# A change to a kernel

A Trainium2 kernel in raw Bass. Each change is traced through the code before it is run; then its result is given, and at the end why.

## The inputs

From the reference program:

~~~python
kernel_name = 'mk_early_fusion_d1_tok_img512_r4_22b54b'
~~~

The reference program's inputs, by name, type and shape:

~~~text
x: float32 [8, 3, 112, 112]
txt: float32 [8, 128, 128]
L0_tok_W_patch: float32 [768, 128]
L0_tok_b_patch: float32 [128]
L0_tok_pos_embed: float32 [1, 49, 128]
L0_tok_W_coord: float32 [128, 8]
L0_tok_b_coord: float32 [8]
L0_tok_W_spinor: float32 [128, 4]
L0_tok_b_spinor: float32 [4]
L0_tok_W_embed: float32 [8, 128]
L0_tok_b_embed: float32 [128]
L0_tok_ln_gamma: float32 [128]
L0_tok_ln_beta: float32 [128]
L0_tok_W_out: float32 [128, 128]
L0_tok_b_out: float32 [128]
L0_attn_W_qkv: float32 [128, 384]
L0_attn_b_qkv: float32 [384]
L0_attn_W_out: float32 [128, 128]
L0_attn_b_out: float32 [128]
L0_attn_decay_logits: float32 [8]
L0_attn_ln_g: float32 [128]
L0_attn_ln_b: float32 [128]
L0_ffn_attn_w: float32 [128, 1]
L0_ffn_attn_b: float32 [1]
L0_ffn_gate_w: float32 [128, 8]
L0_ffn_gate_b: float32 [8]
L0_ffn_w1: float32 [8, 128, 512]
L0_ffn_b1: float32 [8, 512]
L0_ffn_w2: float32 [8, 512, 128]
L0_ffn_b2: float32 [8, 128]
~~~

## The kernel

This version passes the check below. Parts that the changes do not touch are left out, as marked.

~~~python
from contextlib import ExitStack
import numpy as np
import concourse.bass as bass
from concourse import mybir
F32 = mybir.dt.float32
BF16 = mybir.dt.bfloat16
I32 = mybir.dt.int32
U32 = mybir.dt.uint32
ALU = mybir.AluOpType
ACT = mybir.ActivationFunctionType
AX_X = mybir.AxisListType.X
BATCH, CHANNELS, IMAGE, PATCH = 8, 3, 112, 16
GRID = IMAGE // PATCH
PATCHES = GRID * GRID
PATCH_DIM = CHANNELS * PATCH * PATCH
PATCH_CHUNKS = PATCH_DIM // 128
TEXT = 128
D = 128
COORDS, SPINOR = 8, 4
SPINOR_AT = 32
SEQ = PATCHES + TEXT
COLS = BATCH * SEQ
TOK_COLS = BATCH * PATCHES
TOK_HALF = TOK_COLS // 2
HEADS = 8
HEAD = D // HEADS
EXPERTS, HIDDEN, TOP = 8, 512, 2
HID_CHUNKS = HIDDEN // 128
EPS = 1e-5
PER = 2
GROUPS = BATCH // PER
GC = PER * SEQ
BANK = 512
LO = 128
HI = SEQ - LO
PAIR_COLS = 2 * SEQ + 2 * HI
UNITS = BATCH * TOP
WARM_UPS = 10
LATE_GROUPS = (1, 2, 3)
TEXT_A, TEXT_B, IMG_A, IMG_B = range(4)
SET_COLS = (BATCH // 2 * TEXT, BATCH // 2 * TEXT, TOK_HALF, TOK_HALF)
SET_AT = [sum(SET_COLS[:n]) for n in range(5)]
MATS = [("center", D), ("ones_mean", D), ("coord_spinor", D), ("pos", PATCHES), ("embed", D), ("spinor_sum", D),
# ... lines 44 to 46 left out
VECS = ["b_patch", "b_coord_spinor", "b_embed", "tok_gamma", "tok_beta", "b_tok_out", "b_q", "b_k", "b_attn_out",
        "decay", "attn_gamma", "attn_beta", "pool_w", "pool_b"]
EARLY = 6
AT = {}
for _name, _n in MATS[:EARLY] + [(_v, 1) for _v in VECS] + MATS[EARLY:]:
    AT[_name] = (sum(n for _, n in AT.values()), _n)
PARAM_COLS = sum(n for _, n in AT.values())
EARLY_COLS = AT[MATS[EARLY][0]][0]
W1_AT, W2_AT, B1_AT, B2_AT = 0, HIDDEN, 2 * HIDDEN, 2 * HIDDEN + HID_CHUNKS
EXPERT_COLS = B2_AT + 1
def build(nc, patches, text, w_patch, params, experts, out):
    ctx = ExitStack()
    with ctx:
        def sb(name, shape, dt=F32):
            return ctx.enter_context(nc.sbuf_tensor(name, shape, dt))
        def sem(name):
            return ctx.enter_context(nc.semaphore(name))
# ... lines 64 to 97 left out
        eps_col = sb("eps_col", [128, 2])
        euler = sb("euler", [PER, EXPERTS])
        v_all = [sb(f"v_all{p}", [128, 2 * HEADS, 2 * HEAD]) for p in range(2)]
        s_all = [sb(f"s_all{p}", [128, HEADS // 2, PAIR_COLS]) for p in range(2)]
# ... lines 102 to 113 left out
        pooled = sb("pooled", [128, BATCH])
        gl = sb("gl", [PER, GROUPS, 5, EXPERTS])
        gate_idx = sb("gate_idx", [PER, GROUPS, EXPERTS], U32)
        gate_cat = sb("gate_cat", [PER, GROUPS, 2, TOP])
        gate_rows = sb("gate_rows", [PER, GROUPS, 2, PER * TOP])
        gate_all = sb("gate_all", [128, UNITS])
        expert_of = sb("expert_of", [1, UNITS], I32)
        w_slots = sb("w_slots", [128, 4, EXPERT_COLS])
        hid_slots = sb("hid_slots", [128, 2, HID_CHUNKS, SEQ])
        eo_slots = sb("eo_slots", [128, 2, SEQ])
        acc_sb = sb("acc_sb", [128, SEQ])
        w_fix = [w_slots[:, k, :] for k in range(4)]
        hid = [hid_slots[:, k, :, :] for k in range(2)]
        eo = [eo_slots[:, k, :] for k in range(2)]
        acc = acc_sb[:]
        out_sb = rden
        ps = ctx.enter_context(nc.psum_tensor("ps", [128, 8 * BANK], F32))
        def P(name):
            at, n = AT[name]
            return prm[:, at:at + n]
        def bank(k, n=GC, rows=slice(0, 128), at=0):
            return ps[rows, k * BANK + at:k * BANK + at + n]
        def gcols(t, g):
            return t[:, g * GC:(g + 1) * GC]
        def bcols(t, b):
            return t[:, b * SEQ:(b + 1) * SEQ]
        def rcols(t, b):
            return t[:, bass.ds(b * SEQ, SEQ)]
        VALUE, AV, POST_X, POST_Y = range(4, 8)
        ROW = 32
        PAIRS = HEADS // 2
        HIGH_AT = 2 * SEQ
        def row_group(j):
            return slice(ROW * j, ROW * j + ROW)
        def score_banks(n):
            two = ps[:, 2 * n * BANK:(2 * n + 2) * BANK].rearrange("p (k c) -> p k c", k=2)
            return two[:, :, 0:PAIR_COLS]
        OUT_BANKS = (AV, VALUE)
        GATE_AT = PER * SEQ
        SPREAD_AT = GATE_AT + EXPERTS
        GATE_BANKS = (VALUE, 3, POST_X, POST_X)
        SPREAD_BANKS = (3, POST_Y, POST_X, POST_Y)
        def post_x(g):
            return (POST_X, POST_Y, POST_X, VALUE)[g]
        def out_var_bank(g):
            return 0 if g == GROUPS - 2 else post_y(g)
        def post_y(g):
            return (POST_Y, POST_X, POST_Y, AV)[g]
        SET_BANKS = ((4, 5, 5, 4), (6, 7, 7, 6), (1, 0, 0, 1), (AV, AV, POST_Y, POST_X))
        def set_view(t, s):
            half = s % 2
            by_batch = t[:, :].rearrange("p (b l) -> p b l", b=BATCH)[:, half * BATCH // 2:(half + 1) * BATCH // 2, :]
            return by_batch[:, :, 0:PATCHES] if s >= IMG_A else by_batch[:, :, PATCHES:SEQ]
        def shaped(flat):
            return flat.rearrange("p (b l) -> p b l", b=BATCH // 2)
        def out_place(u, k):
            if isinstance(u, int) and u < 2:
                return bank(POST_Y, SEQ, at=u * SEQ)
            return bank(OUT_BANKS[k % 2], SEQ)
        def set_bank(s, which):
            if s == IMG_B and which < 2:
                return bank(AV, SET_COLS[s], at=which * SET_COLS[s])
            return bank(SET_BANKS[s][which], SET_COLS[s])
        def dense(t, s):
            return t[:, SET_AT[s]:SET_AT[s + 1]]
        def set_decay(t, s):
            part = t[:, 0:PATCHES] if s >= IMG_A else t[:, PATCHES:SEQ]
            return part.unsqueeze(1).to_broadcast([128, BATCH // 2, part.shape[1]])
        def tok_bank(a, which):
            return bank(2 * a + which, TOK_HALF)
        patch_w_loaded = sem("patch_w_loaded")
        early_params_loaded = sem("early_params_loaded")
        patches_loaded = [sem(f"patches_loaded{n}") for n in range(2)]
        params_loaded = sem("params_loaded")
        masks_ready = sem("masks_ready")
        pair_mask_ready = sem("pair_mask_ready")
        bias_v_ready = sem("bias_v_ready")
        late_masked = sem("late_masked")
        pair_decay_ready = sem("pair_decay_ready")
# ... lines 193 to 229 left out
        out_done = sem("out_done")
        out_squared = sem("out_squared")
        out_var_done = sem("out_var_done")
        out_log = sem("out_log")
        out_rstd_ready = sem("out_rstd_ready")
        h1_centered = sem("h1_centered")
# ... lines 236 to 238 left out
        h1_rstd_ready = sem("h1_rstd_ready")
        score_bias_ready = sem("score_bias_ready")
        pool_exp_ready = sem("pool_exp_ready")
        down_done = sem("down_done")
        up_done = sem("up_done")
# ... lines 244 to 263 left out
        copy_scores_done = sem("copy_scores_done")
        masked = sem("masked")
        copied = sem("copied")
        att_ready = sem("att_ready")
        h1_ready = sem("h1_ready")
        out_mul = sem("out_mul")
        h1_normed = sem("h1_normed")
        score_done = sem("score_done")
        score_max_ready = sem("score_max_ready")
# ... lines 273 to 275 left out
        gates_summed = sem("gates_summed")
        gate_step = [sem(f"gate_step{n}") for n in range(GROUPS)]
        gate_rows_ready = sem("gate_rows_ready")
        gate_bcast_done = sem("gate_bcast_done")
# ... lines 280 to 297 left out
        def _(pool):
# ... lines 299 to 303 left out
            nc.gpsimd.tensor_scalar(mask_all[:, 2 * SEQ:PAIR_COLS].rearrange("p (r l) -> p r l", r=2),
                                    P("causal")[:, LO - HI:LO].unsqueeze(1).to_broadcast([128, 2, HI]),
                                    P("causal")[:, LO - HI - 1:LO - HI], None, ALU.subtract).then_inc(masks_ready, 1)
            nc.gpsimd.tensor_copy(bias_v2[:].rearrange("p (n c) -> p n c", n=2),
                                  P("bias_v").unsqueeze(1).to_broadcast([128, 2, D])).then_inc(bias_v_ready, 1)
            def decay_keys(s):
                pool.wait_ge(k_elu_ready[s], 1)
                nc.gpsimd.tensor_tensor(set_view(k_dec, s), set_view(k_seq, s), set_decay(decay_k, s),
                                        ALU.mult).then_inc(k_dec_ready[s], 1)
            def multiply_sums(g):
                pool.wait_ge(q_elu_ready[TEXT_A + g // 2], 1)
                pool.wait_ge(q_elu_ready[IMG_A + g // 2], 1)
                pool.wait_ge(k_sum_ready, PER * (g + 1))
                nc.gpsimd.tensor_tensor(gcols(qk_sum, g), gcols(q_seq, g), gcols(k_sum, g),
                                        ALU.mult).then_inc(qk_sum_ready, 1)
            def add_beta(a):
                half = slice(a * COLS // 2, (a + 1) * COLS // 2)
                pool.wait_ge(text_loaded[a], 16)
                pool.wait_ge(tok_in_h, a + 1)
                nc.gpsimd.tensor_scalar(h_beta[:, half], h[:, half], P("attn_beta"), None, ALU.add)\
                    .then_inc(h_beta_ready, 1)
            def mask_copies(b):
                pool.wait_ge(copied, b + 1)
                pair = s_all[b % 2][:, 2:4, :]
                low = pair[:, :, 0:2 * SEQ].rearrange("p j (r l) -> p j r l", r=2)[:, :, :, 0:LO]
                for j in range(2):
                    nc.gpsimd.affine_select(low[:, j], low[:, j], [[0, 2], [1, LO]], ALU.is_ge, 0.0, base=0,
                                            channel_multiplier=-1).then_inc(late_masked, 1)
                nc.gpsimd.tensor_tensor(pair[:, :, HIGH_AT:PAIR_COLS], pair[:, :, HIGH_AT:PAIR_COLS],
                                        mask_all[:, HIGH_AT:PAIR_COLS].unsqueeze(1)
                                        .to_broadcast([128, 2, 2 * HI]), ALU.mult).then_inc(late_masked, 1)
            pool.wait_ge(decay_ready, 2)
            pool.wait_ge(masks_ready, 3)
            multiply_sums(0)
            mask_copies(0)
            multiply_sums(1)
            mask_copies(1)
            decay_keys(TEXT_B)
            mask_copies(2)
            add_beta(0)
            mask_copies(3)
            multiply_sums(2)
            mask_copies(4)
            mask_copies(5)
            multiply_sums(3)
            add_beta(1)
            mask_copies(6)
            mask_copies(7)
            for g in LATE_GROUPS:
                pool.wait_ge(gates_shifted, g - LATE_GROUPS[0] + 1)
                nc.gpsimd.tensor_tensor(gl[:, g, 2, :], euler[:], gl[:, g, 4, :], ALU.pow).then_inc(gate_exp_ready, 1)
        @block.scalar
        def _(act):
            nc.scalar.dma_start(patch_in[:, 0, :, :], patches[:, 0, :, :]).then_inc(patches_loaded[0], 16)
            nc.scalar.dma_start(set_view(h, TEXT_A), text[:, 0:BATCH // 2, :]).then_inc(text_loaded[0], 16)
            nc.scalar.dma_start(set_view(h, TEXT_B), text[:, BATCH // 2:BATCH, :]).then_inc(text_loaded[1], 16)
            nc.scalar.preload_act_table_set("natural_log_exp_and_others")
            act.wait_ge(early_params_loaded, 16)
            nc.scalar.activation(lam[:, 0:1], P("decay"), ACT.Exp, scale=-1.0).then_inc(setup_act, 1)
            def square_of_set(s):
                act.wait_ge(ln1_centered[s], 1)
                nc.scalar.activation(dense(sq1, s), set_bank(s, 0), ACT.Square).then_inc(ln1_squared[s], 1)
            def log_of_set(s):
                act.wait_ge(ln1_var_done[s], 1)
                nc.scalar.activation(dense(sq1, s), set_bank(s, 1), ACT.Ln, bias=eps_col[:, 0:1])\
                    .then_inc(ln1_log[s], 1)
            def rstd_of_set(s):
                act.wait_ge(ln1_log[s], 1)
                nc.scalar.activation(dense(rstd1, s), dense(sq1, s), ACT.Exp, scale=-0.5)\
                    .then_inc(ln1_rstd_ready[s], 1)
            def q_exponent(s):
                act.wait_ge(q_done[s], 1)
                nc.scalar.activation(dense(q_exp, s), set_bank(s, 2), ACT.Exp, bias=P("b_q"))\
                    .then_inc(q_parts_ready[s], 1)
            def q_positive(s):
                nc.scalar.activation(set_view(q_seq, s), shaped(set_bank(s, 2)), ACT.Relu, bias=P("b_q"))\
                    .then_inc(q_parts_ready[s], 1)
            def q_parts(s):
                q_exponent(s)
                q_positive(s)
# ... lines 384 to 404 left out
            def manifold_bias(a):
                act.wait_ge(manifold_done, a + 1)
                nc.scalar.activation(manifold[:, a, :], tok_bank(a, 0), ACT.Identity, bias=P("b_embed"))\
                    .then_inc(manifold_ready, 1)
            def tok_square(a):
                act.wait_ge(tok_centered, a + 1)
                nc.scalar.activation(tok_sq[:, a, :], tok_bank(a, 0), ACT.Square).then_inc(tok_squared, 1)
# ... lines 412 to 441 left out
            def copy_late(b):
                act.wait_ge(copy_scores_done, b + 1)
                nc.scalar.activation(s_all[b % 2][:, 2:4, :], score_banks(1), ACT.Identity).then_inc(copied, 1)
# ... lines 445 to 452 left out
            def square_out(g):
                act.wait_ge(out_done, g + 1)
                nc.scalar.activation(sq2[:, g % 2, :], bank(post_x(g)), ACT.Square, bias=out_stat[:, 3:4])\
                    .then_inc(out_squared, 1)
            def rstd_out(g):
                act.wait_ge(out_var_done, g + 1)
                nc.scalar.activation(sq2[:, g % 2, :], bank(out_var_bank(g)), ACT.Ln, bias=eps_col[:, 0:1])\
                    .then_inc(out_log, 1)
                act.wait_ge(out_log, g + 1)
                nc.scalar.activation(rstd2[:, g % 2, :], sq2[:, g % 2, :], ACT.Exp, scale=-0.5)\
                    .then_inc(out_rstd_ready, 1)
            def square_h1(g):
                act.wait_ge(h1_centered, g + 1)
                nc.scalar.activation(sq2[:, g % 2, :], bank(post_y(g)), ACT.Square).then_inc(h1_squared, 1)
            def rstd_h1(g):
                act.wait_ge(h1_var_done, g + 1)
                nc.scalar.activation(sq2[:, g % 2, :], bank(post_x(g)), ACT.Ln, bias=eps_col[:, 0:1])\
                    .then_inc(h1_log, 1)
                act.wait_ge(h1_log, g + 1)
                nc.scalar.activation(rstd2[:, g % 2, :], sq2[:, g % 2, :], ACT.Exp, scale=-0.5)\
                    .then_inc(h1_rstd_ready, 1)
            def exp_pool(g):
                act.wait_ge(score_bias_ready, g + 1)
                for b in (PER * g, PER * g + 1):
                    nc.scalar.activation(bcols(pool_exp, b), bank(post_x(g), SEQ, at=(b % PER) * SEQ), ACT.Exp,
                                         bias=score_bias[:, b:b + 1], accum_out=exp_sum[:, b:b + 1])\
                        .then_inc(pool_exp_ready, 1)
            def gelu_hidden(u, k):
                if not isinstance(u, int) or u >= 2:
                    act.wait_ge(down_done, u - 1)
                for c in range(HID_CHUNKS):
                    if c % 2 == 0:
                        act.wait_ge(up_done, u * 2 + (c // 2 + 1))
                    nc.scalar.activation(hid[k % 2][:, c, :], bank(2 * (k % 2) + c // 2, SEQ, at=(c % 2) * SEQ),
                                         ACT.Gelu, bias=w_fix[k][:, B1_AT + c:B1_AT + c + 1]).then_inc(hid_ready, 1)
            def exp_gate(g):
                act.wait_ge(gate_shift_ready, g + 1)
                nc.scalar.activation(gl[:, g, 2, :], gl[:, g, 0, :], ACT.Exp, bias=gl[:, g, 1, 0:1],
                                     accum_out=gl[:, g, 1, 1:2]).then_inc(gate_exp_ready, 1)
            copy_late(0)
            square_of_set(IMG_B)
            q_parts(TEXT_B)
            log_of_set(IMG_B)
            rstd_of_set(IMG_B)
            k_parts(TEXT_B)
            copy_late(1)
            den_reciprocal(0)
            q_parts(IMG_B)
            k_parts(IMG_B)
            copy_late(2)
            den_reciprocal(1)
            copy_late(3)
            square_out(0)
            rstd_out(0)
            copy_late(4)
            den_reciprocal(2)
            square_h1(0)
            rstd_h1(0)
            copy_late(5)
            square_out(1)
            exp_pool(0)
            rstd_out(1)
            copy_late(6)
            den_reciprocal(3)
            square_h1(1)
            rstd_h1(1)
            exp_gate(0)
            copy_late(7)
            square_out(2)
            exp_pool(1)
            rstd_out(2)
            last = GROUPS - 1
            square_out(last)
            square_h1(last - 1)
            rstd_out(last)
            rstd_h1(last - 1)
            nc.scalar.preload_act_table(ACT.Gelu)
            gelu_hidden(0, 0)
            gelu_hidden(1, 1)
            square_h1(last)
            nc.scalar.preload_act_table_set("natural_log_exp_and_others")
            rstd_h1(last)
            exp_pool(last - 1)
            exp_pool(last)
            nc.scalar.preload_act_table(ACT.Gelu)
            def gelu_out(u, k):
                if isinstance(u, int) and u == 0:
                    act.wait_ge(down_done, 2)
                else:
                    act.wait_ge(down_done, u + 1)
                if not isinstance(u, int) or u >= 2:
                    act.wait_ge(acc_ready, u - 1)
                nc.scalar.activation(eo[k % 2], out_place(u, k), ACT.Gelu,
                                     bias=w_fix[k][:, B2_AT:B2_AT + 1]).then_inc(eo_ready, 1)
            for k in range(2):
                gelu_hidden(k + 2, k + 2)
                gelu_out(k, k)
            gelu_out(2, 2)
            with act.Fori(1, UNITS // 4) as i:
                for k in range(4):
                    gelu_hidden(i * 4 + k, k)
                    gelu_out(i * 4 + (k - 1), (k + 3) % 4)
            gelu_out(UNITS - 1, 3)
        @block.vector
        def _(dve):
            dve.memset(eps_col[:, 0:1], EPS).then_inc(setup_vec, 1)
            dve.memset(eps_col[:, 1:2], 1e-6).then_inc(setup_vec, 1)
            dve.memset(ones[:], 1.0).then_inc(setup_vec, 1)
# ... lines 561 to 580 left out
            def projection_bias():
                dve.wait_ge(v_done, 1)
                dve.tensor_tensor(out_stat[:, 3:4], P("b_attn_out"), bank(VALUE, 1, at=2 * D), ALU.subtract)\
                    .then_inc(w_out_step, 1)
# ... lines 585 to 590 left out
            def pair_masks():
                dve.wait_ge(params_loaded, 16)
                dve.tensor_reduce(pair_mask[:], P("head_mask").rearrange("p (j r) -> p r j", r=2), axis=AX_X,
                                  op=ALU.add).then_inc(pair_mask_ready, 1)
# ... lines 595 to 600 left out
            def coordinates(a):
                dve.wait_ge(coords_done, a + 1)
                dve.tensor_scalar(coord_spin[0:COORDS, a, :], bank(2 * a + 1, TOK_HALF, slice(0, COORDS)),
                                  P("b_coord_spinor")[0:COORDS, :], None, ALU.add).then_inc(coords_ready, 1)
# ... lines 605 to 618 left out
            def tokens_out(a):
                dve.wait_ge(tok_out_done, a + 1)
                dve.tensor_scalar(set_view(h, IMG_A + a), shaped(tok_bank(a, 0)), P("b_tok_out"), None,
                                  ALU.add).then_inc(tok_in_h, 1)
            def normalize_set(s):
                dve.wait_ge(ln1_rstd_ready[s], 1)
                dve.tensor_tensor(set_view(xn, s), shaped(set_bank(s, 0)), shaped(dense(rstd1, s)),
                                  ALU.mult).then_inc(ln1_normed[s], 1)
            def elu_q(s):
                dve.wait_ge(q_parts_ready[s], 2)
                dve.scalar_tensor_tensor(out=set_view(q_seq, s), in0=shaped(dense(q_exp, s)), scalar=1.0,
                                         in1=set_view(q_seq, s), op0=ALU.min, op1=ALU.add).then_inc(q_elu_ready[s], 1)
            def pair_queries(s):
                at, n = (0, PATCHES) if s >= IMG_A else (PATCHES, TEXT)
                shape = [128, 2, BATCH // 2, n]
                pairs = q_pair[:].rearrange("p r (b l) -> p r b l", l=SEQ)
# ... lines 635 to 641 left out
            def elu_k(s):
                dve.wait_ge(k_parts_ready[s], 2)
                dve.scalar_tensor_tensor(out=set_view(k_seq, s), in0=shaped(dense(k_exp, s)), scalar=1.0,
                                         in1=set_view(k_seq, s), op0=ALU.min, op1=ALU.add).then_inc(k_elu_ready[s], 1)
            def decay_keys(s):
                dve.wait_ge(k_elu_ready[s], 1)
                dve.tensor_tensor(set_view(k_dec, s), set_view(k_seq, s), set_decay(decay_k, s),
                                  ALU.mult).then_inc(k_dec_ready[s], 1)
            def running_sums(b):
                dve.wait_ge(k_elu_ready[TEXT_A + b // 4], 1)
                dve.wait_ge(k_elu_ready[IMG_A + b // 4], 1)
                dve.tensor_tensor_scan(bcols(k_sum, b), lam[:, 3:4].to_broadcast([128, SEQ]), bcols(k_seq, b), 0.0,
                                       ALU.mult, ALU.add).then_inc(k_sum_ready, 1)
# ... lines 655 to 678 left out
            def add_value_bias(b):
                dve.wait_ge(v_done, b + 1)
                if b >= 2:
                    dve.wait_ge(av_done, b - 1)
                if b == 0:
                    dve.wait_ge(bias_v_ready, 1)
                halves = v_all[b % 2][:].rearrange("p (j r) (a c) -> p j (r a) c", r=2, a=2)[:, :, 0:4:3, :]
                dve.tensor_tensor(halves, bank(VALUE, 2 * D).rearrange("p (j r c) -> p j r c", r=2, c=HEAD),
                                  bias_v2[:].rearrange("p (j r c) -> p j r c", r=2, c=HEAD),
                                  ALU.add).then_inc(v_ready, 1)
            def mask(b):
                dve.wait_ge(mask_scores_done, b + 1)
                if b == 0:
                    dve.wait_ge(masks_ready, 3)
                dve.tensor_tensor(s_all[b % 2][:, 0:2, :], score_banks(0),
                                  mask_all[:].unsqueeze(1).to_broadcast([128, 2, PAIR_COLS]),
                                  ALU.mult).then_inc(masked, 1)
            def divide(b):
                dve.wait_ge(rden_ready, b // PER + 1)
                dve.wait_ge(av_done, b + 1)
                dve.tensor_tensor(bcols(att, b), bank(AV, SEQ), bcols(rden, b), ALU.mult).then_inc(att_ready, 1)
            def residual(g):
                dve.wait_ge(out_rstd_ready, g + 1)
                if g >= 2:
                    dve.wait_ge(h1_ready, g - 1)
                dve.scalar_tensor_tensor(out=attn_x[:, g % 2, :], in0=bank(post_x(g)), scalar=out_stat[:, 3:4],
                                         in1=rstd2[:, g % 2, :], op0=ALU.add, op1=ALU.mult).then_inc(out_mul, 1)
                dve.wait_ge(h_beta_ready, g // 2 + 1)
                dve.wait_ge(out_mul, g + 1)
                dve.scalar_tensor_tensor(out=gcols(h1, g), in0=attn_x[:, g % 2, :], scalar=P("attn_gamma"),
                                         in1=gcols(h_beta, g), op0=ALU.mult, op1=ALU.add).then_inc(h1_ready, 1)
            def normalize_h1(g):
                dve.wait_ge(h1_rstd_ready, g + 1)
                dve.tensor_tensor(gcols(xn3, g), bank(post_y(g)), rstd2[:, g % 2, :], ALU.mult).then_inc(h1_normed, 1)
            def score_shifts(g):
                two = slice(PER * g, PER * g + PER)
                dve.wait_ge(score_done, g + 1)
                dve.tensor_reduce(score_neg_max[:, two], bank(post_x(g)).rearrange("p (b l) -> p b l", b=PER),
                                  axis=AX_X, op=ALU.max, negate=True).then_inc(score_max_ready, 1)
                dve.wait_ge(score_max_ready, g + 1)
                dve.tensor_scalar(score_bias[:, two], score_neg_max[:, two], P("pool_b"), P("pool_b"), ALU.subtract,
                                  ALU.add).then_inc(score_bias_ready, 1)
            def pool_group(g):
                two = slice(PER * g, PER * g + PER)
                for b in (PER * g, PER * g + 1):
                    dve.wait_ge(pool_exp_ready, b + 1)
                    dve.scalar_tensor_tensor(out=pool_prod[:, b % 2, :], in0=bcols(xn3, b), scalar=1.0,
                                             in1=bcols(pool_exp, b), op0=ALU.mult, op1=ALU.mult,
                                             accum_out=pooled_raw[:, b:b + 1]).then_inc(pooled_step, 1)
                dve.reciprocal(exp_rsum[:, two], exp_sum[:, two]).then_inc(pooled_step, 1)
                dve.wait_ge(pooled_step, 3 * (g + 1))
                dve.tensor_tensor(pooled[:, two], pooled_raw[:, two], exp_rsum[:, two], ALU.mult)\
                    .then_inc(pooled_ready, 1)
            def gate_logits(g):
                dve.wait_ge(gate_done, g + 1)
                dve.tensor_tensor(gl[:, g, 0, :], bank(GATE_BANKS[g], EXPERTS, slice(0, PER), at=GATE_AT),
                                  P("bias_gate")[0:PER, :], ALU.add).then_inc(gate_logits_ready, 1)
                dve.wait_ge(gate_logits_ready, g + 1)
                dve.tensor_reduce(gl[:, g, 1, 0:1], gl[:, g, 0, :], axis=AX_X, op=ALU.max, negate=True)\
                    .then_inc(gate_shift_ready, 1)
            def gate_top(*groups):
                for g in groups:
                    dve.wait_ge(gate_exp_ready, g + 1)
                    if g in LATE_GROUPS:
                        dve.wait_ge(gates_summed, g - LATE_GROUPS[0] + 1)
                    dve.reciprocal(gl[:, g, 1, 2:3], gl[:, g, 1, 1:2]).then_inc(gate_step[g], 1)
                for g in groups:
                    dve.wait_ge(gate_step[g], 1)
                    dve.tensor_scalar(gl[:, g, 3, :], gl[:, g, 2, :], gl[:, g, 1, 2:3], None, ALU.mult)\
                        .then_inc(gate_step[g], 1)
                for g in groups:
                    dve.wait_ge(gate_step[g], 2)
                    dve.max(gl[:, g, 4, :], gl[:, g, 3, :]).then_inc(gate_step[g], 1)
                for g in groups:
                    dve.wait_ge(gate_step[g], 3)
                    dve.max_index(gate_idx[:, g, :], gl[:, g, 4, :], gl[:, g, 3, :]).then_inc(gate_step[g], 1)
                    dve.scalar_tensor_tensor(out=gl[:, g, 1, 3:4], in0=gl[:, g, 4, 0:1], scalar=1e-9,
                                             in1=gl[:, g, 4, 1:2], op0=ALU.add, op1=ALU.add)\
                        .then_inc(gate_step[g], 1)
                for g in groups:
                    dve.wait_ge(gate_step[g], 5)
                    dve.tensor_copy(gate_cat[:, g, 1, :], gate_idx[:, g, 0:TOP]).then_inc(gate_step[g], 1)
                    dve.reciprocal(gl[:, g, 1, 4:5], gl[:, g, 1, 3:4]).then_inc(gate_step[g], 1)
                for g in groups:
                    dve.wait_ge(gate_step[g], 7)
                    dve.tensor_scalar(gate_cat[:, g, 0, :], gl[:, g, 4, 0:TOP], gl[:, g, 1, 4:5], None, ALU.mult)\
                        .then_inc(gate_step[g], 1)
                for g in groups:
                    dve.wait_ge(gate_step[g], 8)
                    for kind in range(2):
                        dve.tensor_tensor(gate_rows[:, g, kind, :].rearrange("p (b s) -> p b s", s=TOP),
                                          P("diag")[0:PER, 0:PER * TOP].rearrange("p (b s) -> p b s", s=TOP),
                                          gate_cat[:, g, kind, :].unsqueeze(1).to_broadcast([PER, PER, TOP]),
                                          ALU.mult).then_inc(gate_rows_ready, 1)
            def shift_gates(g):
                dve.wait_ge(gate_shift_ready, g + 1)
                dve.tensor_scalar(gl[:, g, 4, :], gl[:, g, 0, :], gl[:, g, 1, 0:1], None, ALU.add)\
                    .then_inc(gates_shifted, 1)
            def sum_gates(g):
                dve.wait_ge(gate_exp_ready, g + 1)
                dve.reduce_sum(gl[:, g, 1, 1:2], gl[:, g, 2, :], axis=AX_X).then_inc(gates_summed, 1)
            def keep_gates(g):
                n = PER * TOP
                dve.wait_ge(gate_bcast_done, g + 1)
                src = SPREAD_BANKS[g]
                dve.tensor_copy(gate_all[:, g * n:(g + 1) * n], bank(src, n, at=SPREAD_AT)).then_inc(gates_ready, 1)
                dve.tensor_copy(expert_of[:, g * n:(g + 1) * n], bank(src, n, slice(0, 1), at=SPREAD_AT + n))\
                    .then_inc(gates_ready, 1)
            dve.wait_ge(v_zeroed, 3)
            projection_bias()
            add_value_bias(0)
            running_sums(0)
            running_sums(1)
            mask(0)
            normalize_set(IMG_B)
            add_value_bias(1)
            running_sums(2)
            running_sums(3)
            mask(1)
            elu_q(TEXT_B)
            divide(0)
            add_value_bias(2)
            pair_queries(TEXT_B)
            elu_k(TEXT_B)
            mask(2)
            elu_q(IMG_B)
            divide(1)
            add_value_bias(3)
            pair_queries(IMG_B)
            elu_k(IMG_B)
            mask(3)
            decay_keys(IMG_B)
            divide(2)
            add_value_bias(4)
            running_sums(4)
            running_sums(5)
            residual(0)
            mask(4)
            divide(3)
            add_value_bias(5)
            running_sums(6)
            running_sums(7)
            normalize_h1(0)
            mask(5)
            divide(4)
            score_shifts(0)
            add_value_bias(6)
            pool_group(0)
            residual(1)
            mask(6)
            divide(5)
            add_value_bias(7)
            gate_logits(0)
            normalize_h1(1)
            mask(7)
            divide(6)
            score_shifts(1)
            gate_top(0)
            pool_group(1)
            keep_gates(0)
            divide(7)
            residual(2)
            gate_logits(1)
            shift_gates(1)
            last = GROUPS - 1
            def fetch(u, k):
                if not isinstance(u, int) or u >= 4:
                    dve.wait_ge(eo_ready, u - 3)
                e = dve.value_load(expert_of[0:1, bass.ds(u, 1)], min_val=0, max_val=EXPERTS - 1)
                dve.tensor_copy(w_fix[k], expert_w[:, bass.ds(e, 1), :].rearrange("p a n -> p (a n)"))\
                    .then_inc(w_fixed, 1)
            def combine(b, u):
                dve.wait_ge(eo_ready, u + 1)
                dve.scalar_tensor_tensor(out=acc, in0=eo[0], scalar=gate_all[:, bass.ds(u, 1)],
                                         in1=rcols(h1, b), op0=ALU.mult, op1=ALU.add).then_inc(acc_ready, 1)
            def combine_last(b, u):
                dve.wait_ge(acc_ready, u)
                dve.wait_ge(eo_ready, u + 1)
                dve.scalar_tensor_tensor(out=rcols(out_sb, b), in0=eo[1], scalar=gate_all[:, bass.ds(u, 1)],
                                         in1=acc, op0=ALU.mult, op1=ALU.add).then_inc(acc_ready, 1)
                dve.wait_ge(acc_ready, u + 1)
            dve.wait_ge(experts_loaded, 16)
            dve.wait_ge(gates_ready, 2)
            fetch(0, 0)
            fetch(1, 1)
            residual(last)
            normalize_h1(last - 1)
            sum_gates(1)
            gate_top(1)
            score_shifts(last - 1)
            keep_gates(1)
            fetch(2, 2)
            fetch(3, 3)
            normalize_h1(last)
            score_shifts(last)
            pool_group(last - 1)
            gate_logits(last - 1)
            shift_gates(last - 1)
            dve.wait_ge(gates_ready, 4)
            fetch(4, 0)
            pool_group(last)
            combine(0, 0)
            fetch(5, 1)
            combine_last(0, 1)
            gate_logits(last)
            shift_gates(last)
            combine(1, 2)
            fetch(6, 2)
            sum_gates(last - 1)
            gate_top(last - 1)
            combine_last(1, 3)
            fetch(7, 3)
            sum_gates(last)
            gate_top(last)
            keep_gates(last - 1)
            keep_gates(last)
            dve.wait_ge(gates_ready, 2 * GROUPS)
            with dve.Fori(1, UNITS // 4 - 1) as i:
                for n in range(2):
                    u = i * 4 + 2 * n
                    combine(i * 2 + n, u)
                    fetch(u + 4, 2 * n)
                    combine_last(i * 2 + n, u + 1)
                    fetch(u + 5, 2 * n + 1)
            for n in range(2):
                combine(BATCH - 2 + n, UNITS - 4 + 2 * n)
                combine_last(BATCH - 2 + n, UNITS - 3 + 2 * n)
        @block.tensor
        def _(pe):
            def mm(*args, **kw):
                return nc.tensor.matmul(*args, **kw)
            qkv = P("qkv")
            center = P("center")
            mean = P("ones_mean")
            def keep_warm(products, at):
                for _ in range(products):
                    mm(bank(at, SEQ), ones[:, 0:128], ones[:], start=True, stop=True)
# ... lines 916 to 922 left out
            def coordinates(a):
                pe.wait_ge(x_ready, a + 1)
                mm(tok_bank(a, 1), P("coord_spinor"), x_tok[:, a, :], start=True, stop=True)\
                    .then_inc(coords_done, 1)
# ... lines 927 to 932 left out
            def tok_center(a):
                pe.wait_ge(enh_ready, a + 1)
                mm(tok_bank(a, 0), center, x_enh[:, a, :], start=True, stop=True).then_inc(tok_centered, 1)
            def tok_variance(a):
                pe.wait_ge(tok_squared, a + 1)
                mm(tok_bank(a, 1), mean, tok_sq[:, a, :], start=True, stop=True).then_inc(tok_var_done, 1)
            def tok_project(a):
                pe.wait_ge(tok_normed, a + 1)
                mm(tok_bank(a, 0), P("tok_out"), tok_n[:, a, :], start=True, stop=True).then_inc(tok_out_done, 1)
            def center_set(s):
                if s >= IMG_A:
                    pe.wait_ge(tok_in_h, s - IMG_A + 1)
                else:
                    pe.wait_ge(text_loaded[s], 16)
                mm(set_bank(s, 0), center, set_view(h, s), start=True, stop=True).then_inc(ln1_centered[s], 1)
            def variance_set(s):
                pe.wait_ge(ln1_squared[s], 1)
                mm(set_bank(s, 1), mean, dense(sq1, s), start=True, stop=True).then_inc(ln1_var_done[s], 1)
            def project_q(s):
                pe.wait_ge(ln1_normed[s], 1)
                if s == IMG_B:
                    pe.wait_ge(q_parts_ready[TEXT_B], 2)
                mm(set_bank(s, 2), qkv[:, 0:D], set_view(xn, s), start=True, stop=True).then_inc(q_done[s], 1)
            def project_k(s):
                pe.wait_ge(ln1_normed[s], 1)
                if s == IMG_B:
                    pe.wait_ge(k_parts_ready[TEXT_B], 2)
                mm(set_bank(s, 3), qkv[:, D:2 * D], set_view(xn, s), start=True, stop=True).then_inc(k_done[s], 1)
            pe.wait_ge(setup_vec, 3)
            keep_warm(WARM_UPS, POST_Y)
            pe.wait_ge(patch_w_loaded, 16)
            embed(0, 0, PATCH_CHUNKS)
# ... lines 965 to 980 left out
            project_q(IMG_A)
            project_k(IMG_A)
            def denominators(g):
                pe.wait_ge(qk_sum_ready, g + 1)
                pe.wait_ge(v_ready, (2, 3, 5, 7)[g])
                mm(bank(VALUE), P("block_ones"), gcols(qk_sum, g), start=True, stop=True).then_inc(den_done, 1)
            def values(b):
                if b == 0:
                    pe.wait_ge(k_parts_ready[TEXT_A], 2)
                else:
                    pe.wait_ge(v_ready, b)
                if b == 1:
                    pe.wait_ge(w_out_step, 5)
                if b in (2, 3, 5, 7):
                    pe.wait_ge(den_log_ready, (2, 3, 5, 7).index(b) + 1)
                at = b * SEQ
                mm(bank(VALUE, D), xn[:, at:at + LO], qkv[:, 2 * D:3 * D], start=True, stop=True)
                if b == 0:
                    mm(bank(VALUE, 1, at=2 * D), mean, P("b_attn_out"), start=True, stop=True)
                mm(bank(VALUE, D, at=D), xn[:, at + HI:at + SEQ], qkv[:, 2 * D:3 * D], start=True, stop=True)\
                    .then_inc(v_done, 1)
            def scores(b):
                at = b * SEQ
                if b % 4 == 0:
                    pe.wait_ge(q_pair_ready[TEXT_A + b // 4], 1)
                    pe.wait_ge(q_pair_ready[IMG_A + b // 4], 1)
                    pe.wait_ge(k_dec_ready[TEXT_A + b // 4], 1)
                    pe.wait_ge(k_dec_ready[IMG_A + b // 4], 1)
                if b == 0:
                    pe.wait_ge(tok_in_h, 2)
                else:
                    pe.wait_ge(masked, b)
                    pe.wait_ge(copied, b)
                for j in range(PAIRS):
                    mm(bank(j, 2 * SEQ), k_dec[row_group(j), at:at + LO], q_pair[row_group(j), :, at:at + SEQ],
                       start=True, stop=True)
                for j in range(PAIRS):
                    high = mm(bank(j, 2 * HI, at=HIGH_AT), k_dec[row_group(j), at + HI:at + SEQ],
                              q_pair[row_group(j), :, at + LO:at + SEQ], start=True, stop=True)
                    if j == 1:
                        high.then_inc(mask_scores_done, 1)
                high.then_inc(copy_scores_done, 1)
            def attend(b):
                pe.wait_ge(v_ready, b + 1)
                pe.wait_ge(masked, b + 1)
                pe.wait_ge(late_masked, 3 * b + 3)
                if b == 0:
                    pe.wait_ge(ln1_normed[IMG_B], 1)
                else:
                    pe.wait_ge(att_ready, b)
                p = b % 2
                for r in range(2):
                    for j in range(PAIRS):
                        mm(bank(AV, SEQ, row_group(j)), v_all[p][:, 2 * j + r, :],
                           s_all[p][:, j, r * SEQ:(r + 1) * SEQ], start=(r == 0), stop=False)
                    for j in range(PAIRS):
                        last = mm(bank(AV, HI, row_group(j), at=LO), v_all[p][:, HEADS + 2 * j + r, :],
                                  s_all[p][:, j, HIGH_AT + r * HI:HIGH_AT + (r + 1) * HI], start=False, stop=(r == 1))
                last.then_inc(av_done, 1)
            def project_out(g):
                pe.wait_ge(att_ready, PER * (g + 1))
                if g == 0:
                    pe.wait_ge(k_parts_ready[IMG_B], 2)
                mm(bank(post_x(g)), w_out_c[:], gcols(att, g), start=True, stop=True).then_inc(out_done, 1)
            def variance_out(g):
                pe.wait_ge(out_squared, g + 1)
                if g == 0:
                    pe.wait_ge(q_parts_ready[IMG_B], 2)
                elif g == GROUPS - 2:
                    pe.wait_ge(masked, BATCH)
                elif g < GROUPS - 1:
                    pe.wait_ge(pool_exp_ready, PER * g)
                mm(bank(out_var_bank(g)), mean, sq2[:, g % 2, :], start=True, stop=True).then_inc(out_var_done, 1)
            def center_h1(g):
                pe.wait_ge(h1_ready, g + 1)
                mm(bank(post_y(g)), center, gcols(h1, g), start=True, stop=True).then_inc(h1_centered, 1)
            def variance_h1(g):
                pe.wait_ge(h1_squared, g + 1)
                mm(bank(post_x(g)), mean, sq2[:, g % 2, :], start=True, stop=True).then_inc(h1_var_done, 1)
            def pool_scores(g):
                pe.wait_ge(h1_normed, g + 1)
                mm(bank(post_x(g)), pool_w128[:], gcols(xn3, g), start=True, stop=True).then_inc(score_done, 1)
            def gates(g):
                pe.wait_ge(pooled_ready, g + 1)
                if g == 0:
                    pe.wait_ge(v_ready, BATCH)
                elif g == 1:
                    pe.wait_ge(gates_ready, 2)
                elif g == GROUPS - 2:
                    pe.wait_ge(pool_exp_ready, PER * (g + 1))
                else:
                    pe.wait_ge(gate_logits_ready, g)
                mm(bank(GATE_BANKS[g], EXPERTS, slice(0, PER), at=GATE_AT), pooled[:, PER * g:PER * g + PER], P("gate"),
                   start=True, stop=True).then_inc(gate_done, 1)
            def spread_gates(g):
                pe.wait_ge(gate_rows_ready, 2 * (g + 1))
                if g == 0:
                    pe.wait_ge(copied, BATCH)
                elif g == 1:
                    pe.wait_ge(h1_normed, GROUPS - 1)
                elif g == GROUPS - 2:
                    pe.wait_ge(gate_logits_ready, GROUPS)
                else:
                    pe.wait_ge(eo_ready, 2)
                mm(bank(SPREAD_BANKS[g], 2 * PER * TOP, at=SPREAD_AT), ones[0:PER, 0:128],
                   gate_rows[:, g, :, :].rearrange("p k n -> p (k n)"), start=True, stop=True)\
                    .then_inc(gate_bcast_done, 1)
            values(0)
            tok_center(1)
            center_set(TEXT_B)
            tok_variance(1)
            variance_set(TEXT_B)
            tok_project(1)
            scores(0)
            center_set(IMG_B)
            project_q(TEXT_B)
            project_k(TEXT_B)
            variance_set(IMG_B)
            values(1)
            scores(1)
            denominators(0)
            attend(0)
            project_q(IMG_B)
            project_k(IMG_B)
            values(2)
            scores(2)
            denominators(1)
            attend(1)
            values(3)
            scores(3)
            project_out(0)
            attend(2)
            values(4)
            variance_out(0)
            scores(4)
            denominators(2)
            attend(3)
            center_h1(0)
            values(5)
            variance_h1(0)
            scores(5)
            attend(4)
            pool_scores(0)
            project_out(1)
            values(6)
            variance_out(1)
            scores(6)
            denominators(3)
            attend(5)
            center_h1(1)
            values(7)
            variance_h1(1)
            gates(0)
            scores(7)
            attend(6)
            pool_scores(1)
            project_out(2)
            spread_gates(0)
            last = GROUPS - 1
            def up(u, k, b):
                pe.wait_ge(w_fixed, u + 1)
                if not isinstance(u, int) or u >= 2:
                    pe.wait_ge(hid_ready, u * 4 - 4)
                for c in range(HID_CHUNKS):
                    last = mm(bank(2 * (k % 2) + c // 2, SEQ, at=(c % 2) * SEQ),
                              w_fix[k][:, W1_AT + 128 * c:W1_AT + 128 * (c + 1)], rcols(xn3, b), start=True, stop=True)
                    if c % 2:
                        last.then_inc(up_done, 1)
            def down(u, k):
                pe.wait_ge(hid_ready, u * 4 + 4)
                if not isinstance(u, int) or u >= 3:
                    pe.wait_ge(eo_ready, u - 1)
                for c in range(HID_CHUNKS):
                    last = mm(out_place(u, k), w_fix[k][:, W2_AT + 128 * c:W2_AT + 128 * (c + 1)],
                              hid[k % 2][:, c, :], start=(c == 0), stop=(c == HID_CHUNKS - 1))
                last.then_inc(down_done, 1)
            attend(7)
            variance_out(last - 1)
            gates(1)
            project_out(last)
            keep_warm(2, 2)
            center_h1(last - 1)
            variance_out(last)
            variance_h1(last - 1)
            up(0, 0, 0)
            pe.wait_ge(gate_logits_ready, 2)
            up(1, 1, 0)
            center_h1(last)
            pool_scores(last - 1)
            spread_gates(1)
            pe.wait_ge(gates_ready, 4)
            down(0, 0)
            variance_h1(last)
            down(1, 1)
            up(2, 2, 1)
            pool_scores(last)
            up(3, 3, 1)
            gates(last - 1)
            down(2, 2)
            pe.wait_ge(pool_exp_ready, BATCH)
            for k in range(4):
                up(4 + k, k, 2 + k // TOP)
                down(3 + k, (k + 3) % 4)
                if k == 0:
                    gates(last)
                elif k < 3:
                    spread_gates(last - 2 + k)
            with pe.Fori(2, UNITS // 4) as i:
                for k in range(4):
                    up(i * 4 + k, k, i * 2 + k // 2)
                    down(i * 4 + (k - 1), (k + 3) % 4)
            down(UNITS - 1, 3)
def _param_array(t):
    prm = np.zeros((128, PARAM_COLS), np.float32)
    def put(name, a, row=0):
        at, n = AT[name]
        a = np.asarray(a, np.float32)
        a = a[:, None] if a.ndim == 1 else a
        prm[row:row + a.shape[0], at:at + a.shape[1]] = a
    at, _ = AT["coord_spinor"]
    put("coord_spinor", t["L0_tok_W_coord"])
    prm[:, at + SPINOR_AT:at + SPINOR_AT + SPINOR] = t["L0_tok_W_spinor"]
    put("embed", t["L0_tok_W_embed"])
    put("tok_out", t["L0_tok_W_out"])
    put("qkv", t["L0_attn_W_qkv"])
    put("attn_out", t["L0_attn_W_out"])
    put("gate", t["L0_ffn_gate_w"])
    put("bias_v", np.broadcast_to(t["L0_attn_b_qkv"][2 * D:], (128, D)))
    put("bias_gate", np.broadcast_to(t["L0_ffn_gate_b"], (128, EXPERTS)))
# ... lines 1210 to 1235 left out
    put("pool_b", np.broadcast_to(t["L0_ffn_attn_b"], (128,)))
    return prm
def kernel(**inputs):
    import concourse.bacc as _bacc
# ... lines 1240 to 1255 left out
    args = [nc.dram_tensor(k, a.shape, mybir.dt.from_np(a.dtype), kind="ExternalInput").ap()
            for k, a in arrays.items()]
    out = nc.dram_tensor("out", (D, COLS), F32, kind="ExternalOutput").ap()
    build(nc, *args, out)
    r = _run(nc, [arrays], core_ids=[0])
    return np.ascontiguousarray(r.results[0]["out"].reshape(D, BATCH, SEQ).transpose(1, 2, 0))
~~~

## The check

Each version is built for the chip and then run in the instruction-level simulator with its race detector on. The run must end, and the outputs must be finite and agree with the reference within bounds. A version can fail by a data race, a semaphore race, a deadlock, NaN or inf, wrong values, a read of memory that it has not written, or a refusal by the build. The simulator fills memory that was never written with NaN and refuses most reads of bytes that still belong to an earlier tile.

## Change 1, to the kernel above

~~~diff
--- before.py
+++ after.py
@@ -152,11 +152,11 @@
         GATE_AT = PER * SEQ
         SPREAD_AT = GATE_AT + EXPERTS
         GATE_BANKS = (VALUE, 3, POST_X, POST_X)
-        SPREAD_BANKS = (3, POST_Y, POST_X, POST_Y)
+        SPREAD_BANKS = (3, POST_X, POST_X, POST_Y)
         def post_x(g):
             return (POST_X, POST_Y, POST_X, VALUE)[g]
         def out_var_bank(g):
-            return 0 if g == GROUPS - 2 else post_y(g)
+            return 0 if g in (1, 2) else post_y(g)
         def post_y(g):
             return (POST_Y, POST_X, POST_Y, AV)[g]
         SET_BANKS = ((4, 5, 5, 4), (6, 7, 7, 6), (1, 0, 0, 1), (AV, AV, POST_Y, POST_X))
@@ -334,19 +334,19 @@
                                         .to_broadcast([128, 2, 2 * HI]), ALU.mult).then_inc(late_masked, 1)
             pool.wait_ge(decay_ready, 2)
             pool.wait_ge(masks_ready, 3)
+            add_beta(0)
+            add_beta(1)
             multiply_sums(0)
             mask_copies(0)
             multiply_sums(1)
             mask_copies(1)
             decay_keys(TEXT_B)
             mask_copies(2)
-            add_beta(0)
             mask_copies(3)
             multiply_sums(2)
             mask_copies(4)
             mask_copies(5)
             multiply_sums(3)
-            add_beta(1)
             mask_copies(6)
             mask_copies(7)
             for g in LATE_GROUPS:
@@ -523,8 +523,8 @@
             rstd_out(2)
             last = GROUPS - 1
             square_out(last)
+            rstd_out(last)
             square_h1(last - 1)
-            rstd_out(last)
             rstd_h1(last - 1)
             nc.scalar.preload_act_table(ACT.Gelu)
             gelu_hidden(0, 0)
@@ -808,10 +808,10 @@
             elu_k(IMG_B)
             mask(3)
             decay_keys(IMG_B)
+            running_sums(4)
+            running_sums(5)
             divide(2)
             add_value_bias(4)
-            running_sums(4)
-            running_sums(5)
             residual(0)
             mask(4)
             divide(3)
@@ -833,13 +833,11 @@
             mask(7)
             divide(6)
             score_shifts(1)
+            divide(7)
             gate_top(0)
+            residual(2)
+            keep_gates(0)
             pool_group(1)
-            keep_gates(0)
-            divide(7)
-            residual(2)
-            gate_logits(1)
-            shift_gates(1)
             last = GROUPS - 1
             def fetch(u, k):
                 if not isinstance(u, int) or u >= 4:
@@ -860,16 +858,18 @@
             dve.wait_ge(experts_loaded, 16)
             dve.wait_ge(gates_ready, 2)
             fetch(0, 0)
+            residual(last)
+            gate_logits(1)
+            shift_gates(1)
             fetch(1, 1)
-            residual(last)
             normalize_h1(last - 1)
             sum_gates(1)
             gate_top(1)
-            score_shifts(last - 1)
             keep_gates(1)
             fetch(2, 2)
             fetch(3, 3)
             normalize_h1(last)
+            score_shifts(last - 1)
             score_shifts(last)
             pool_group(last - 1)
             gate_logits(last - 1)
@@ -1011,6 +1011,8 @@
                 else:
                     pe.wait_ge(masked, b)
                     pe.wait_ge(copied, b)
+                if b == 6:
+                    pe.wait_ge(out_log, 2)
                 for j in range(PAIRS):
                     mm(bank(j, 2 * SEQ), k_dec[row_group(j), at:at + LO], q_pair[row_group(j), :, at:at + SEQ],
                        start=True, stop=True)
@@ -1046,13 +1048,13 @@
                 pe.wait_ge(out_squared, g + 1)
                 if g == 0:
                     pe.wait_ge(q_parts_ready[IMG_B], 2)
-                elif g == GROUPS - 2:
-                    pe.wait_ge(masked, BATCH)
                 elif g < GROUPS - 1:
-                    pe.wait_ge(pool_exp_ready, PER * g)
+                    pe.wait_ge(masked, (6, BATCH)[g - 1])
                 mm(bank(out_var_bank(g)), mean, sq2[:, g % 2, :], start=True, stop=True).then_inc(out_var_done, 1)
             def center_h1(g):
                 pe.wait_ge(h1_ready, g + 1)
+                if g in (1, 2):
+                    pe.wait_ge(pool_exp_ready, PER * g)
                 mm(bank(post_y(g)), center, gcols(h1, g), start=True, stop=True).then_inc(h1_centered, 1)
             def variance_h1(g):
                 pe.wait_ge(h1_squared, g + 1)
@@ -1113,29 +1115,30 @@
             values(4)
             variance_out(0)
             scores(4)
+            attend(3)
             denominators(2)
-            attend(3)
             center_h1(0)
             values(5)
             variance_h1(0)
             scores(5)
             attend(4)
+            project_out(1)
             pool_scores(0)
-            project_out(1)
+            variance_out(1)
             values(6)
-            variance_out(1)
             scores(6)
+            attend(5)
             denominators(3)
-            attend(5)
             center_h1(1)
             values(7)
             variance_h1(1)
             gates(0)
             scores(7)
             attend(6)
+            project_out(2)
             pool_scores(1)
-            project_out(2)
-            spread_gates(0)
+            attend(7)
+            variance_out(2)
             last = GROUPS - 1
             def up(u, k, b):
                 pe.wait_ge(w_fixed, u + 1)
@@ -1154,26 +1157,25 @@
                     last = mm(out_place(u, k), w_fix[k][:, W2_AT + 128 * c:W2_AT + 128 * (c + 1)],
                               hid[k % 2][:, c, :], start=(c == 0), stop=(c == HID_CHUNKS - 1))
                 last.then_inc(down_done, 1)
-            attend(7)
-            variance_out(last - 1)
-            gates(1)
             project_out(last)
             keep_warm(2, 2)
+            spread_gates(0)
+            variance_out(last)
             center_h1(last - 1)
-            variance_out(last)
             variance_h1(last - 1)
+            gates(1)
             up(0, 0, 0)
             pe.wait_ge(gate_logits_ready, 2)
             up(1, 1, 0)
             center_h1(last)
-            pool_scores(last - 1)
+            down(0, 0)
+            variance_h1(last)
             spread_gates(1)
             pe.wait_ge(gates_ready, 4)
-            down(0, 0)
-            variance_h1(last)
+            pool_scores(last - 1)
             down(1, 1)
+            pool_scores(last)
             up(2, 2, 1)
-            pool_scores(last)
             up(3, 3, 1)
             gates(last - 1)
             down(2, 2)
~~~

### Trace

1. Hunks in order.
 - `SPREAD_BANKS[1]` goes from POST_Y (7) to POST_X (6).
 - `out_var_bank(1)` goes from post_y(1)=6 to bank 0.
 - Pool: both `add_beta` calls move ahead of `multiply_sums(0)`.
 - ACT: `rstd_out(last)` now precedes `square_h1(last - 1)`.
 - DVE: `running_sums(4/5)` go before `divide(2)`; `divide(7)`, `residual(2)`, `keep_gates(0)`, `pool_group(1)`, `gate_logits(1)`, `shift_gates(1)`, `residual(last)` and `score_shifts(last - 1)` are reordered.
 - PE: `scores(6)` gains `out_log` 2; `variance_out(1)` waits `masked` 6 in place of `pool_exp_ready` 2; `center_h1(1/2)` gains `pool_exp_ready` 2/4.
 - PE order: `attend(3)` goes before `denominators(2)`, and `attend(5)` before `denominators(3)`; `project_out(1)` before `pool_scores(0)`; `variance_out(1)` before `values(6)`; `project_out(2)` before `pool_scores(1)`; `attend(7)`, `spread_gates(0)`, `gates(1)`, `down(0,0)`, `variance_h1(last)` and the pool scores are moved.

2. Bank 0 for `variance_out(1)`. Its previous reader is `mask(5)`, through score_banks(0), which raises `masked` to 6. The new wait is `(6, BATCH)[g - 1]` = 6 at g=1. The reader of its result is the Ln in `rstd_out(1)`, which raises `out_log` to 2, and `scores(6)` waits on exactly that before overwriting bank 0. Both sides are closed.

3. Can that new wait make a cycle? On ACT, `exp_pool(0)` precedes `rstd_out(1)` and needs `score_shifts(0)`, which follows `mask(5)` and `divide(4)` on DVE. These need `scores(5)`, `attend(4)` and `pool_scores(0)`, all issued ahead of `scores(6)`. No cycle.

4. Pool's `add_beta(1)` needs `tok_in_h` 2, which `scores(0)` also requires. Pool's `multiply_sums(0)` now waits behind it. The DVE call of `tokens_out` is not printed, and neither is the storage of `h_beta`, so any aliasing there is left open. No printed line shows a cycle.

5. `project_out(1)` writes bank post_x(1)=7. Previous user of bank 7: `center_h1(0)` writes post_y(0)=7; `square_h1(0)` on ACT reads it; `normalize_h1(0)` on DVE reads it through `bank(post_y(g))`, then raises `h1_normed` to 1. Before the change, `pool_scores(0)`, with `pe.wait_ge(h1_normed, g + 1)`, stood in front of `project_out(1)` in the PE queue. Now it stands behind. Does another wait replace it?

6. Waits met by PE between `variance_h1(0)` and `project_out(1)`:
 - `scores(5)`: `masked` 5 (`mask(4)`) and `copied` 5 (`copy_late(4)`, before `square_h1(0)` on ACT).
 - `attend(4)`: `v_ready` 5 (`add_value_bias(4)`), `masked` 5, `late_masked` 15 (Pool's `mask_copies(4)`), `att_ready` 4.
 - `project_out(1)`: `att_ready` 4, which is `divide(3)`.
 DVE order is `mask(4)`, `divide(3)`, `add_value_bias(5)`, `running_sums(6)`, `running_sums(7)`, `normalize_h1(0)`, `mask(5)`, `divide(4)`. Every DVE increment awaited lies before `normalize_h1(0)`. That instruction itself starts only after `h1_rstd_ready` 1, two further ACT activations after `variance_h1(0)`. `variance_h1(0)` waits `h1_squared`, which orders only the ACT read. Nothing orders the DVE read of bank 7, columns 0 to GC, before the PE overwrite.

7. The same form recurs at g=2. `project_out(2)` writes bank 6, holding `center_h1(1)` for `normalize_h1(1)`. It waits `att_ready` 6, which is `divide(5)`; DVE order is `divide(5)`, `add_value_bias(7)`, `gate_logits(0)`, `normalize_h1(1)`. `gates(0)` waits only `v_ready` 8 and `pooled_ready` 1. `scores(7)` and `attend(6)` ask for `masked` 7, from `mask(6)`. The `h1_normed` 2 wait has moved behind here too.

8. `down(0,0)` writes `bank(POST_Y, SEQ, at=0)`, bank 7, where `center_h1(2)` left its result for `normalize_h1(2)`. The old guard was `spread_gates(1)` with `h1_normed` 3, ahead of `down(0,0)`; now it comes after. `down(0,0)` waits `hid_ready` 4. `up(1)` waits `w_fixed` 2, from `fetch(1,1)`, and `center_h1(3)` waits `h1_ready` 4; both precede `normalize_h1(2)` on DVE. A third unguarded read.

9. The tail for deadlock: `spread_gates(0)` needs `gate_top(0)`, which follows `divide(7)`, and `attend(7)` is now earlier on PE. `residual(2)` needs `variance_out(2)`, also earlier. `gates(1)` needs `keep_gates(0)` and `pool_group(1)`, which need nothing later from PE. `variance_h1(3)` needs `square_h1(3)` after `gelu_hidden(1)`, fed by `up(1)`. No cycle appears.

10. Weighing: the Trainium skill says engines run unsynchronised except through semaphores, and a PE write against a VectorE access in one bank and quadrant is a collision. The first fault reached is `project_out(1)` against `normalize_h1(0)` in bank 7; the other two repeat it. The missing ordering holds on every schedule, so a race detector should report it before values are compared. Forecast: a data race.

Verdict before the run: it fails with a data race (chance of passing: 4 in 100).

### Result

The version failed with a data race.

~~~text
PsumBankConflict: PSUM bank conflict (core 0): PE WRITE(ps) and the earlier DVE READ(ps) both use PSUM bank 7, partitions 0-31, and nothing orders them: the earlier instruction is DVE instruction #77 and engine PE is only synchronized with DVE instructions through #73.
Prior Instruction I-625 : DVE TensorTensor wait:S[h1_rstd_ready]>=1 out=[dt.float32@k_sum_set:[[1416, 128], [1, 354]]] in=[dt.float32@ps_set+3584:[[4096, 128], [1, 354]], dt.float32@rstd1_set:[[1416, 128], [1, 354]]] op=AluOpType.mult  update:S[h1_normed]++1
Current Instruction I-1441 :  PE Matmult wait:S[att_ready]>=4 out=[dt.float32@ps_set+3584:[[4096, 128], [1, 354]]] in=[dt.float32@att_set+354:[[1416, 128], [1, 354]], dt.float32@w_out_c_set:[[128, 128], [1, 128]]] start_tensor_calc=True stop_tensor_calc=True tile_size=(128, 128) tile_position=(0, 0)  update:S[out_done]++1
~~~

## Trying a fix

Steps 5 and 6 found it: in bank 7, #73 is `divide(3)` and #77 is `normalize_h1(0)`, which `att_ready` 4 misses. A repair can supply `h1_normed` 1 at `project_out(1)`, and likewise 2 at `project_out(2)` (step 7) and 3 at `down(0, 0)` (step 8).

~~~diff
--- before.py
+++ after.py
@@ -1042,4 +1042,6 @@
             def project_out(g):
                 pe.wait_ge(att_ready, PER * (g + 1))
+                if g in (1, 2):
+                    pe.wait_ge(h1_normed, g)
                 if g == 0:
                     pe.wait_ge(k_parts_ready[IMG_B], 2)
@@ -1169,4 +1171,5 @@
             up(1, 1, 0)
             center_h1(last)
+            pe.wait_ge(h1_normed, GROUPS - 1)
             down(0, 0)
             variance_h1(last)
~~~

Each new wait follows the last DVE read of the bank about to be overwritten. None can close a cycle: `normalize_h1(0)`, `normalize_h1(1)` and `normalize_h1(2)` need only PE work issued before the waiting call, and `fetch(1, 1)` and `gate_logits(1)` are fed earlier too. Banks 0, 3, 4, 5 and 6 trace as ordered. The remaining risk is storage in left-out lines that the early `add_beta` calls might overwrite too soon, since some buffers share storage. Chance of passing: 85 in 100.

The patched version passed the check.

The run confirms that the wait for `h1_normed` 1 at `project_out(1)` orders the reported pair in bank 7 and that no deadlock follows from the patch; the patched version was not run on a chip. The patch cures the fault. Both moved `project_out` calls now wait as `pool_scores` does, so their overlap with the reads is given up. No run tested the waits for steps 7 and 8 alone. The forecast's risk over `h_beta` storage guessed at left-out lines.

## Why change 1 failed

What protected the reads of steps 6 and 7 before the change was a wait that belonged to another call: `pool_scores(g - 1)` stood in front of `project_out(g)` and held PE on `h1_normed` until the read had finished.

The rule is that of the Trainium skill's PSUM page: TensorE and VectorE must not touch one bank and quadrant at once, since the hardware does not arbitrate, raises an error and spoils the read. The same fault can occur on a chip, whenever the two accesses overlap in time. Even without overlap, an early write would destroy the centred values.

The trace in hindsight. The forecast was right, and steps 5 and 6 decided it.

Step 8 is incomplete where it says "The old guard was `spread_gates(1)`". That call did wait for `h1_normed` 3, but `pool_scores(last - 1)` stood earlier still, with `h1_normed` 3, and `gates_ready` 4 also stood before `down(0, 0)`. Its conclusion holds by the printed lines.

The races of steps 7 and 8 were not reported, because the run stopped first. The patched version has waits for both.

Step 4 left `h_beta` storage open, as its lines are left out. The patched version keeps the early `add_beta` calls, which settles that for the simulator, and likewise step 9's search for a cycle.

To carry over. When a matmul moves ahead of another on the PE queue, list the waits of every instruction it overtakes, and check for each PSUM bank it writes that some remaining wait reaches the last reader on another engine.
